# A change to a kernel

A Trainium2 kernel in raw Bass. Each change is traced through the code before it is run; then its result is given, and at the end why.

## The inputs

The reference program's inputs, by name, type and shape:

~~~text
x: float32 [4, 256, 256]
ctx_768: float32 [4, 4096, 192]
mask_BxS2_bf1: bool [4, 4096]
mask_BxS_bf1: bool [4, 256]
L0_xattn_Wq: float32 [256, 256]
L0_xattn_Wk: float32 [192, 256]
L0_xattn_Wv: float32 [192, 256]
L0_xattn_Wo: float32 [256, 256]
L0_attn_Wq: float32 [256, 512]
L0_attn_Wk: float32 [256, 512]
L0_attn_Wv: float32 [256, 512]
L0_attn_Wo: float32 [512, 256]
L0_ffn_gate_W: float32 [8, 256]
L0_ffn_gate_b: float32 [8]
L0_ffn_wi_W: float32 [1024, 256]
L0_ffn_wi_b: float32 [1024]
L0_ffn_wo_W: float32 [256, 1024]
L0_ffn_wo_b: float32 [256]
L0_ffn_lora_A: float32 [8, 4, 256]
L0_ffn_lora_B: float32 [8, 1024, 4]
L1_xattn_Wq: float32 [256, 128]
L1_xattn_Wk: float32 [192, 128]
L1_xattn_Wv: float32 [192, 256]
L1_xattn_W_film_in: float32 [256, 512]
L1_xattn_b_film_in: float32 [512]
L1_xattn_W_film_out: float32 [256, 512]
L1_xattn_b_film_out: float32 [512]
L1_xattn_g_norm_in: float32 [256]
L1_xattn_b_norm_in: float32 [256]
L1_xattn_g_norm_out: float32 [256]
L1_xattn_b_norm_out: float32 [256]
L1_xattn_g_ffn: float32 [256]
L1_xattn_b_ffn: float32 [256]
L1_xattn_W1: float32 [256, 1024]
L1_xattn_b1: float32 [1024]
L1_xattn_W2: float32 [1024, 256]
L1_xattn_b2: float32 [256]
L1_xattn_log_dt: float32 [256]
L1_xattn_A_re: float32 [256, 64]
L1_xattn_A_im: float32 [256, 64]
L1_xattn_C_re: float32 [256, 64]
L1_xattn_C_im: float32 [256, 64]
L1_xattn_D_skip: float32 [256]
L1_xattn_mod_gate: float32 []
L1_attn_Wq: float32 [256, 256]
L1_attn_bq: float32 [256]
L1_attn_Wk: float32 [256, 256]
L1_attn_bk: float32 [256]
L1_attn_Wv: float32 [256, 256]
L1_attn_bv: float32 [256]
L1_attn_Wp: float32 [256, 256]
L1_attn_bp: float32 [256]
L1_ffn_weight: float32 [256, 256]
L1_ffn_bias: float32 [256]
L1_ffn_delta_w: float32 [256, 8]
L1_ffn_delta_act: float32 [1]
~~~

## The kernel

This version passes the check below. Parts that the changes do not touch are left out, as marked.

~~~python
from contextlib import ExitStack, nullcontext
import numpy as np
import concourse.bass as bass
from concourse import mybir
F32 = mybir.dt.float32
BF16 = mybir.dt.bfloat16
I32 = mybir.dt.int32
U8 = mybir.dt.uint8
ALU = mybir.AluOpType
ACT = mybir.ActivationFunctionType
AX = mybir.AxisListType
NB, T, D, NK, CD = 4, 256, 256, 4096, 192
# ... lines 13 to 26 left out
    def up(self, key=None):
        self.n += self.step
        if key is not None:
            assert not self.counted or self.values[key] == self.n, key
            self.values[key] = self.n
        return self.sem, self.step
    def at(self, key):
        return self.sem, self.values[key] if self.counted else 1
# ... lines 35 to 38 left out
class Slots:
# ... lines 40 to 45 left out
    def take(self, key, *until, hold=False):
        n = len(self.aps)
        i = next(k % n for k in range(self.i + 1, self.i + 1 + n) if not self.held[k % n])
        free, self.until[i], self.held[i] = self.until[i], until, hold
        self.i = i
        self.where[key] = i
        return self.aps[i], free
    def release(self, key, *until):
        i = self.where[key]
        self.until[i], self.held[i] = until, False
    def at(self, key):
        return self.aps[self.where[key]]
class Mute:
# ... lines 59 to 62 left out
    max = match_replace = dma_start = wait_ge = then_inc = drain = sem_inc = none
# ... lines 64 to 68 left out
    at = [0] * n
# ... lines 70 to 85 left out
def build(nc, dr, spec, out):
    ctx = ExitStack()
    with ctx:
# ... lines 89 to 94 left out
        def dsig(name):
            return sig("d_" + name, 16)
# ... lines 97 to 100 left out
        def pack(c, name, tile=None):
            n, items = spec[name]
# ... lines 103 to 113 left out
        X = sbt(ctx, "X", [128, 2 * NB, 256])
# ... lines 115 to 122 left out
        LC, LX = dsig("const"), dsig("x")
# ... lines 124 to 155 left out
                    ins = tr(e, bv[:, dt, k * 128:k * 128 + 128], src[:, k, dt * 128:dt * 128 + 128])
            return ins
        def two(ap, a=2):
            return ap.rearrange("p (a t) -> p a t", a=a)
        def row2(v, n=256):
            return v.rearrange("p (o n) -> p o n", o=1).broadcast_to([128, 2, n])
        def load(e, name, t, S):
# ... lines 163 to 169 stand in the diff
            RT = [sbt(c, f"RT{i}", [128, 512]) for i in range(3)]
            VP = sbt(c, "VP", [128, 32, 287])
            P = [sbt(c, f"P{i}", [128, 1024]) for i in range(3)]
            QS = [sbt(c, f"QS{i}", [100, 16, 256], BF16) for i in range(2)]
            QF = [sbt(c, f"QF{i}", [128, 2, 256], BF16) for i in range(3)]
            XN = sbt(c, "XN", [128, 2, 256])
            QR = XN
# ... lines 177 to 190 left out
            MRW = sbt(c, "MRW", [4, 256])
            MB = [sbt(c, f"MB{i}", [4, 256], BF16) for i in range(3)]
            SLOT_K = [0, 0, 1, 0, 2, 1]
            SLOT_Q = [0, 1, 0, 2, 0, 1]
            ring, side = Slots(R[0:2]), Slots([R[2][:, 0:512], R[2][:, 512:1024], B2[0], B2[1]])
            KP, VPS, QP, BP, TP, OP = (sig("x0_" + n) for n in ("key_product", "value_product", "query_product", "bound_product",
                                                               "denominator", "out_product"))
            QK, PV = sig("x0_scores"), sig("x0_weighted")
            KC, EX, ASC = sig("x0_key_copy"), sig("x0_exp"), sig("x0_sum_copy")
            KD, VC, QC, BC, TC, XU = (sig("x0_" + n) for n in ("key_high", "value_copy", "query_parts", "bound", "normalised", "x_added"))
            MRS, MZ, DI = sig("x0_mask_row"), sig("x0_max_rows"), sig("x0_vector_set")
            KG, NP, GI = sig("x0_key_low"), sig("x0_root"), sig("x0_pool_set")
# ... lines 203 to 219 stand in the diff
                        jobs.append(("bound", 0, 0, (kt - 20) // 4))
                return jobs + [("max", 0, 0)]
            def ahead(b, g):
                jobs = [("slots", b, g + 1)] if g < 3 else [("slots", b + 1, 0)] if b < NB - 1 else []
                if g == 2 and b == NB - 1:
                    jobs.append(("load_hla",))
                return jobs
            def beside(b, g, kt):
                more, jobs = b < NB - 1, []
                if g == 2 and more and kt in (4, 26):
                    jobs.append(("mask", b + 1, int(kt == 26)))
                if kt == 2 and b + g > 0:
                    jobs.append(("tail", *divmod(4 * b + g - 1, 4)))
                if kt == 6 and g == 0 and b > 0:
# ... lines 234 to 241 stand in the diff
                    jobs.append(("k", b + 1, 0, (kt - 16) // 2))
                if g == 3 and more and 2 <= kt:
                    jobs.append(("v", b + 1, kt - 2))
                if kt == 24 and (g < 3 or more):
                    jobs.append(("max", *divmod(4 * b + g + 1, 4)))
                return jobs
            def tensor(e):
                def job(kind, b, *at):
                    if kind == "k":
                        tl, ch = at
                        n = chunk(b, 2 * tl, ch)
                        ps, free = side.take(("k", b, tl, ch), (KC, (b, tl, ch)))
# ... lines 254 to 260 stand in the diff
                    elif kind == "v":
                        kt = at[0]
                        n = chunk(b, 1, kt // 4)
                        ks = slice(kt % 4 * 128, kt % 4 * 128 + 128)
# ... lines 265 to 270 stand in the diff
                        mm(e, ps[:, 0:256], CT[n % 3][:, 1, ks], w["Wv"][0:96, 1, :], False, True).then_inc(*VPS.up((b, kt)))
                    elif kind == "q" and at[0] == 1:
                        ps, free = side.take(("qt", b), (QC, ("xt", b)))
                        for s, k in free:
                            e.wait_ge(*s.at(k))
                        if b == 0:
                            e.wait_ge(*LC.at("const"))
# ... lines 278 to 303 left out
                    elif kind == "out":
                        ps, free = side.take(("out", b), (XU, b))
                        for s, k in free:
                            e.wait_ge(*s.at(k))
                        e.wait_ge(*TC.at(("ot", b, 3)))
                        for k2 in range(2):
                            for g in range(4):
                                ins = mm(e, ps[:, k2 * 256:k2 * 256 + 256], OT[:, g, k2 * 128:k2 * 128 + 128], w["Wo"][:, g, :], g == 0, g == 3)
# ... lines 312 to 319 stand in the diff
                        e.reg_load(reg["pe"], FLG[b % 2][g // 2][0:1, 0:1])
                        with e.If_ne(reg["pe"], 1):
# ... lines 322 to 348 stand in the diff
                    b, g = divmod(p, 4)
                    buf = g % 2
                    for kt in range(34):
                        if kt < 32:
                            ps, free = ring.take(("s", p, kt), (EX, (p, kt)))
                            for s, k in free:
                                e.wait_ge(*s.at(k))
# ... lines 356 to 362 stand in the diff
                                ins = mm(e, ps[:, hh * 256:hh * 256 + 256], KST[buf][0:100, hh, kt * 128:kt * 128 + 128],
                                         QS[b % 2][0:100, 4 * g + hh, :], True, True)
                            ins.then_inc(*QK.up((p, kt)))
                        if kt == 0:
                            acc, acc_free = side.take(("acc", p), hold=True)
                        if kt >= 2:
                            k0 = kt - 2
# ... lines 370 to 376 left out
                            for hh in range(4):
                                h = 4 * g + hh
                                ins = mm(e, acc[32 * hh:32 * hh + 32, 0:256], VP[:, k0, 17 * h:17 * h + 32],
                                         P[k0 % 3][:, hh * 256:hh * 256 + 256], k0 == 0, k0 == 31)
                            ins.then_inc(*PV.up((p, k0)))
                        for j in beside(b, g, kt):
                            job(*j)
                    side.release(("acc", p), (ASC, (b, g)))
                job("tail", NB - 1, 3)
                job("out", NB - 1)
            def scalar(e):
                def ctx_load(n):
                    if n < 24 * NB:
                        b, i = n // 24, n % 8
                        src = dr["ctxT"][b].rearrange("(k p) n -> p k n", p=96)[:, :, i * 512:i * 512 + 512]
                        e.dma_start(CT[n % 3][:, :, :], src).then_inc(*CTL[n % 3].up(n))
                def job(kind, b, *at):
                    if kind == "mask" and at[0] == 0:
                        if b > 0:
                            e.wait_ge(*MRS.at(b - 1))
                        e.dma_start(MU[:, :], dr["m2"][b].rearrange("(a k) -> a k", k=128)).then_inc(*MUL.up(b))
                    elif kind == "k":
                        tl, ch = at
                        n = chunk(b, 2 * tl, ch)
                        m = 8 * (2 * b + tl) + ch
                        e.wait_ge(*KP.at((b, tl, ch)))
                        ctx_load(n + 3)
# ... lines 404 to 417 stand in the diff
                    job(*j)
                for p in range(4 * NB):
                    b, g = divmod(p, 4)
                    for kt in range(34):
                        if kt < 32:
                            e.wait_ge(*QK.at((p, kt)))
                            if kt >= 3:
                                e.wait_ge(*PV.at((p, kt - 3)))
                            e.activation(P[kt % 3][:, :], ring.at(("s", p, kt))[:, :], ACT.Exp).then_inc(*EX.up((p, kt)))
                        for j in beside(b, g, kt):
                            job(*j)
                    if p > 0:
                        e.wait_ge(*TC.at(("ot", *divmod(p - 1, 4))))
                    e.wait_ge(*PV.at((p, 31)))
                    acopy(e, AS[:, :], side.at(("acc", p))[:, 0:256]).then_inc(*ASC.up((b, g)))
            def vector(e):
                def job(kind, b, *at):
                    if kind == "mask" and at[0] == 1:
# ... lines 436 to 442 stand in the diff
                        m = 8 * (2 * b + tl) + ch
                        cs = slice(ch * 512, ch * 512 + 512)
                        rt = RT[m % 3]
# ... lines 446 to 452 stand in the diff
                        e.tensor_tensor(rt[:, :], rt[:, :], KS[0][:, cs], ALU.subtract).then_inc(*KD.up(m))
                    elif kind == "v":
                        kt = at[0]
                        if kt == 0:
                            e.wait_ge(*GI.at("ones"))
                        if b > 0:
                            e.wait_ge(*PV.at((4 * b - 1, kt)))
# ... lines 460 to 468 left out
                        norm_apply(e, 0, xb, XN, QC, ("xn", b))
                    elif kind == "q" and at[0] == 1:
                        e.wait_ge(*QP.at(("tr", b)))
                        e.tensor_copy(XT[:, :, :], two(side.at(("qt", b))[:, :])).then_inc(*QC.up(("xt", b)))
                    elif kind == "q" and at[0] == 2:
                        e.wait_ge(*QP.at(("q", b)))
                        e.tensor_scalar(QR[:, :, :], two(side.at(("q", b))[:, :]), 0.25, None, ALU.mult).then_inc(*QC.up(("sc", b)))
# ... lines 476 to 482 stand in the diff
                        e.wait_ge(*QC.now())
                        e.tensor_copy(QF[1][:, :, :], QR[:, :, :]).then_inc(*QC.up())
                        e.wait_ge(*QC.now())
                        e.tensor_tensor(QF[2][:, :, :], QR[:, :, :], QF[1][:, :, :], ALU.subtract).then_inc(*QC.up(("qf", b)))
                    elif kind == "bound":
                        tl, step = at
                        if step == 0:
                            e.wait_ge(*KD.now())
                            e.tensor_reduce(KMX[:, tl:tl + 1], KS[0][:, :], AX.X, ALU.max, apply_absolute_value=True).then_inc(*BC.up())
# ... lines 492 to 509 left out
                    elif kind == "max":
                        g = at[0]
                        base = 33 * (4 * b + g)
                        rs = [ring.at(("max", b, g, j)) for j in range(2)]
                        if b + g > 0:
                            e.wait_ge(*MROW.at(divmod(4 * b + g - 1, 4)))
                        for j in range(3):
                            e.memset(MB[j][:, :], 0.0).then_inc(*MZ.up())
                        e.wait_ge(*BC.at(("flg", b, g // 2)))
                        if "dve" not in reg:
                            reg["dve"] = e.alloc_register("max_flag_dve")
                        e.reg_load(reg["dve"], FLG[b % 2][g // 2][0:1, 0:1])
                        e.wait_ge(*MZ.now())
                        with e.If_ne(reg["dve"], 1):
                            for u in range(32):
                                e.wait_ge(s_gp, base + u + 1)
                                e.tensor_reduce(MX[:, u // 4, u % 4:u % 4 + 1], rs[u % 2][:, :], AX.X, ALU.max).then_inc(s_gd, 1)
# ... lines 527 to 533 stand in the diff
                            e.tensor_tensor(MRW[:, :], MRW[:, :], MB[0][:, :], ALU.subtract)
                            e.drain()
                            e.tensor_copy(MB[1][:, :], MRW[:, :])
                            e.drain()
# ... lines 538 to 544 stand in the diff
                        e.wait_ge(*TP.at((b, g)))
                        e.reciprocal(RC[:, :], side.at(("tail", b, g))[:, 0:256]).then_inc(*TC.up(("rc", b, g)))
                        e.wait_ge(*TC.now())
                        if b > 0 and g == 0:
                            e.wait_ge(*OP.at(b - 1))
                        e.tensor_tensor(OT[:, g, :], AS[:, :], RC[:, :], ALU.mult).then_inc(*TC.up(("ot", b, g)))
                    elif kind == "out":
                        xb = xrows(b)
                        e.wait_ge(*OP.at(b))
                        e.tensor_tensor(xb, two(side.at(("out", b))[:, :]), xb, ALU.add).then_inc(*XU.up(b))
                e.memset(NEG[:, :], -1.0).then_inc(*DI.up())
                e.memset(ONE[:, :], 1.0).then_inc(*DI.up("rows"))
                for j in begin():
                    job(*j)
                for p in range(4 * NB):
                    for kt in range(34):
                        for j in beside(*divmod(p, 4), kt):
# ... lines 562 to 575 stand in the diff
                        tl, ch = at
                        m = 8 * (2 * b + tl) + ch
                        cs = slice(ch * 512, ch * 512 + 512)
                        rt = RT[m % 3]
# ... lines 580 to 586 stand in the diff
                        e.tensor_tensor(KS[2][:, cs], rt[:, :], KS[1][:, cs], ALU.subtract).then_inc(*KG.up(m))
                    elif kind == "q" and at[0] == 0:
                        if b == 0:
# ... lines 590 to 611 stand in the diff
                            e.wait_ge(*QK.at((p - 2, 31)))
                        if g < 2:
# ... lines 614 to 632 stand in the diff
                        e.dma_start(KST[i][r:r + 1, :, :].rearrange("o h k -> o (h k)").rearrange("o (a k) -> o a k", k=128),
                                    NEG[:, :]).then_inc(*KDMA[i].up())
                    e.dma_start(QS[i][96:97, :, :].rearrange("o h k -> o (h k)").rearrange("o (a k) -> o a k", k=128),
                                ONE[:, :]).then_inc(*ONES.up(i))
                for j in begin():
                    job(*j)
                for p in range(4 * NB):
                    for j in ahead(*divmod(p, 4)):
                        job(*j)
            return dict(tensor=tensor, vector=vector, scalar=scalar, gpsimd=gpsimd, sync=sync, slots=(ring, side))
        def stage_hla(c):
# ... lines 644 to 653 left out
            M, V, S, NP, GZ = sig("hla_product"), sig("hla_masked"), sig("hla_copy"), sig("hla_root"), sig("hla_zero")
            DA, DM = w["DA"], w["DM"]
            order = woven([29] * NB, lag=2)
# ... lines 657 to 664 left out
            def tensor(e):
# ... lines 666 to 676 left out
                def heads(nm, b, i, lhs, r0, r1, *until):
# ... lines 678 to 680 left out
                    for j in range(4):
                        cj = slice(128 * i + 32 * j, 128 * i + 32 * j + 32)
                        mm(e, ps[32 * j:32 * j + 32, 0:256], lhs[:, 0, cj], r0[:, j, :], True, False)
# ... lines 684 to 846 left out
            return dict(tensor=tensor, vector=vector, scalar=scalar, gpsimd=gpsimd, sync=sync, slots=(ring, bank))
        def key_projection(c, w, KS, bank):
            CT = [sbt(c, f"CT{i}", [96, 2, 256]) for i in range(4)]
            RT = [sbt(c, f"RT{i}", [128, 256]) for i in range(4)]
            def k_load(e, b, ch):
                if b + ch // 4 > 0:
                    pb, pch = (b, ch - 4) if ch >= 4 else (b - 1, ch + 12)
                    e.wait_ge(*KM1.at((pb, pch)))
                src = dr["ctxT"][b].rearrange("(k p) n -> p k n", p=96)[:, :, ch * 256:ch * 256 + 256]
# ... lines 856 to 864 left out
            def scalar(e, b, c4, free=()):
                for ch in range(4 * c4, min(4 * c4 + 4, 16)):
# ... lines 867 to 871 left out
                    acopy(e, KS[0][:, cs], ps[:, 0:256])
# ... lines 873 to 875 left out
            def vector(e, b, c4, free=()):
                for ch in range(4 * c4 - 4, 4 * c4):
# ... lines 878 to 884 left out
                    e.tensor_tensor(rt[:, :], rt[:, :], KS[0][:, cs], ALU.subtract).then_inc(*KV1.up())
                    e.wait_ge(*KV1.now())
                    e.tensor_copy(KS[1][:, cs], rt[:, :]).then_inc(*KV1.up())
                    e.wait_ge(*KV1.now())
                    e.tensor_tensor(KS[2][:, cs], rt[:, :], KS[1][:, cs], ALU.subtract).then_inc(*KV1.up((b, ch)))
# ... lines 890 to 896 left out
        def stage_moe(c, x1a):
# ... lines 898 to 908 left out
            zs = ["dt", "pr", "pi", "er", "co", "si", "t0", "t1", "nr", "ni", "cr", "ci", "den", "dr", "di", "w1", "w2"]
# ... lines 910 to 913 left out
            M, V, S, NP, GZ, LW = sig("moe_product"), sig("moe_vector"), sig("moe_inter"), sig("moe_root"), sig("moe_zero"), dsig("w_moe")
            W4, V4, S4, G4, M4 = dsig("w_s4d"), sig("s4d_vector"), sig("s4d_function"), sig("s4d_outer"), sig("s4d_kernel")
            s4_steps = 4 + 5 + 6 + 1
            order = woven([15, 15, s4_steps, 6], depth=4)
            def jobs():
# ... lines 919 to 941 left out
            plan = jobs()
# ... lines 943 to 948 left out
            def tensor(e):
                for kind, *at in plan:
# ... lines 951 to 963 left out
                    elif kind == "moe":
# ... lines 965 to 972 left out
                        elif s == 2:
# ... lines 974 to 976 left out
                            if b == 0:
                                e.wait_ge(*LW.at("moe"))
# ... lines 979 to 1063 left out
            def vector(e):
# ... lines 1065 to 1085 left out
                for kind, *at in plan:
                    if kind == "keys":
                        keys["vector"](e, *at)
                    elif kind == "s4d" and at[0] == "setup":
# ... lines 1090 to 1109 left out
                        elif at[1] == 2:
# ... lines 1111 to 1117 left out
                            step("dr", z["t0"], z["t1"], ALU.add)
# ... lines 1119 to 1121 left out
                            step("dr", z["dr"], z["den"], ALU.mult)
                            step("di", z["di"], z["den"], ALU.mult)
                        else:
                            e.wait_ge(*V4.now())
                            e.tensor_copy(Z["w1"][0:64, :], Z["dr"][0:64, :]).then_inc(*V4.up())
                            e.tensor_scalar(Z["w1"][64:128, :], Z["di"][64:128, :], -1.0, None, ALU.mult).then_inc(*V4.up())
                            e.tensor_scalar(Z["w2"][0:64, :], Z["di"][0:64, :], -1.0, None, ALU.mult).then_inc(*V4.up())
                            e.tensor_scalar(Z["w2"][64:128, :], Z["dr"][64:128, :], -1.0, None, ALU.mult).then_inc(*V4.up("w2"))
# ... lines 1130 to 1156 left out
                    elif kind == "moe":
# ... lines 1158 to 1164 left out
                        elif s == 2:
                            if b == 0:
                                e.wait_ge(*LW.at("moe"))
# ... lines 1168 to 1217 left out
            def sync(e):
                load(e, "x1a", x1a[0], LA)
                load(e, "moe", t_moe, LW)
                load(e, "s4d", t_s4, W4)
# ... lines 1222 to 1228 left out
            return dict(tensor=tensor, vector=vector, scalar=scalar, gpsimd=gpsimd, sync=sync, slots=(ring, bank))
        def stage_x1a(c, x1a):
            w = x1a[1]
            ring, bank = Slots(R[0:2]), Slots([B2[0], B2[1], R[2][:, 0:512], R[2][:, 512:1024]])
            KS = [OV[:, 2048 * i:2048 * i + 2048].bitcast(BF16) for i in range(3)]
            keys = key_projection(c, w, KS, bank)
            CN = [sbt(c, f"CN{i}", [128, 4, 192]) for i in range(2)]
            KST = sbt(c, "KST", [97, 2, NK], BF16)
# ... lines 1237 to 1240 left out
            QS = [sbt(c, f"QS{i}", [97, 4, 2, 256], BF16) for i in range(2)]
            QF = sbt(c, "QF", [128, 3, 256], BF16)
            MV = sbt(c, "MV", [128, 2 * NB, 2])
            RSD = sbt(c, "RSD", [128, 2 * NB])
# ... lines 1245 to 1258 left out
            items = [(b, h, k) for b in range(NB) for h in range(4) for k in range(2)]
# ... lines 1260 to 1262 left out
            LM1, MUL, QD = dsig("text_mask"), dsig("x1_mask"), [dsig(f"x1_q{h}") for h in range(4)]
            CNL = [dsig(f"cn{i}") for i in range(2)]
            reg = held
            def jobs():
                plan, beside = [("mask", 0), ("slots", 0), ("q", 0, 0), ("q", 0, 1), ("q", 0, 2), ("s1", 0)], []
# ... lines 1268 to 1277 left out
                for i in range(NI + 2):
                    b, h, k = items[i] if i < NI else (NB, 0, 0)
                    if i + 1 < NI:
                        if items[i + 1][2] == 0:
                            plan.append(("slots", i + 1))
                        plan.append(("s1", i + 1))
                    if b < NB - 1 and (h, k) == (2, 1):
# ... lines 1285 to 1297 left out
                    if b < NB - 1 and (h, k) == (2, 1):
                        plan.append(("mask", b + 1))
                    if 0 < b < NB - 1 and (h, k) == (1, 1):
# ... lines 1301 to 1306 left out
            plan = jobs()
# ... lines 1308 to 1334 left out
            def tensor(e):
                for kind, *at in plan:
# ... lines 1337 to 1354 left out
                    elif kind == "s1":
                        i = at[0]
                        b, h, k = items[i]
                        for c4 in range(4):
# ... lines 1359 to 1364 left out
                            for i2 in range(2):
                                ks = slice(c4 * 1024 + i2 * 512, c4 * 1024 + i2 * 512 + 512)
                                o = ps[:, i2 * 512:i2 * 512 + 512]
                                mm(e, o, QS[b % 2][0:97, h, 0, k * 128:k * 128 + 128], KST[0:97, 0, ks], True, False)
                                ins = mm(e, o, QS[b % 2][0:96, h, 1, k * 128:k * 128 + 128], KST[0:96, 1, ks], False, True)
# ... lines 1370 to 1377 left out
                    elif kind == "s3":
                        bank.release(("f", at[0]), (V, ("fi", at[0])))
                    elif kind == "s4":
# ... lines 1381 to 1408 left out
                        if s == 3:
                            for j in js:
                                bank.release(("acc", j), (S, ("cs", j)))
            def scalar(e):
                for kind, *at in plan:
# ... lines 1414 to 1439 left out
                    elif kind == "s4":
                        js, s = at
                        b = items[js[0]][0]
                        for what, g4 in s4_parts(js, s):
# ... lines 1444 to 1447 left out
                            src = dr["ctxn"][b].rearrange("(g p) d -> p g d", p=128)[:, g4 * 4:g4 * 4 + 4, :]
# ... lines 1449 to 1461 left out
            def vector(e):
                e.wait_ge(*LM1.at("m1"))
                e.tensor_copy(M1F[:, :], M1U[:, :]).then_inc(*QV.up("m1"))
                for a in range(2 * NB):
                    e.bn_stats(BST[:, a, :], X[:, a, :]).then_inc(*QV.up())
                e.wait_ge(*QV.now())
                for a in range(2 * NB):
# ... lines 1469 to 1471 left out
                for i in range(2):
                    e.memset(QS[i][96:97, :, :, :], 1.0).then_inc(*QV.up())
                    e.wait_ge(*QV.now())
                    e.memset(QS[i][96:97, :, 1, :], 0.0).then_inc(*QV.up(("rows", i)))
                for kind, *at in plan:
# ... lines 1477 to 1485 left out
                    elif kind == "q":
                        b, s = at
                        if s == 0:
                            if b == 0:
                                e.wait_ge(*G.at("rs"))
# ... lines 1491 to 1496 left out
                        elif s == 2:
# ... lines 1498 to 1501 left out
                            e.tensor_copy(QF[:, 0, :], QR).then_inc(*QV.up())
                            e.wait_ge(*QV.now())
                            e.tensor_tensor(QR, QR, QF[:, 0, :], ALU.subtract).then_inc(*QV.up())
                            e.wait_ge(*QV.now())
                            e.tensor_copy(QF[:, 1, :], QR).then_inc(*QV.up())
                            e.wait_ge(*QV.now())
                            e.tensor_tensor(QF[:, 2, :], QR, QF[:, 1, :], ALU.subtract).then_inc(*QV.up(("qf", b)))
# ... lines 1509 to 1565 left out
            def gpsimd(e):
                e.wait_ge(*QV.at("ve"))
                e.tensor_tensor(RSD[:, :], RSD[:, :], cst["nhalf"][:, 0:1].broadcast_to([128, 2 * NB]), ALU.pow).then_inc(*G.up("rs"))
# ... lines 1569 to 1583 left out
            def sync(e):
                def k_slots(i):
                    b, h, k = items[i]
                    e.wait_ge(*KC1.at((b, 15)))
                    e.wait_ge(*KV1.at((b, 15)))
                    if i > 0:
                        e.wait_ge(*M.at(("s", i - 1, 3)))
                    for a in range(2):
                        for s in range(3):
                            e.dma_start(KST[32 * s:32 * s + 32, a, :], KS[KA[a][s]][32 * h:32 * h + 32, :]).then_inc(*KSD.up(i if a + s == 3 else None))
                        if a == 0:
                            if h == 0:
                                e.wait_ge(*MRV.at(b))
                            e.dma_start(KST[96:97, 0, :].rearrange("o (a k) -> o a k", k=128), MR[:, :]).then_inc(*KSD.up())
                e.dma_start(M1U[:, :], dr["m1"]).then_inc(*LM1.up("m1"))
                for kind, *at in plan:
                    if kind == "keys":
                        keys["sync"](e, *at)
                    elif kind == "mask":
# ... lines 1603 to 1605 left out
                        e.dma_start(MU[:, :], dr["m2"][b].rearrange("(a k) -> a k", k=128)).then_inc(*MUL.up(b))
                    elif kind == "slots":
                        k_slots(at[0])
                    elif kind == "q" and at[1] == 2:
# ... lines 1610 to 1613 left out
                        for h in range(4):
                            for s in range(3):
                                src = QF[32 * h:32 * h + 32, s:s + 2, :] if s < 2 else QF[32 * h:32 * h + 32, 0:1, :].broadcast_to([32, 2, 256])
                                e.dma_start(QS[b % 2][32 * s:32 * s + 32, h, :, :], src).then_inc(*QD[h].up(b if s == 2 else None))
                    elif kind == "load_x1b":
                        e.wait_ge(*KSD.at(items.index((NB - 1, 3, 0))))
                        load(e, "x1b", OV[:, 0:spec["x1b"][0]], LB)
            return dict(tensor=tensor, vector=vector, scalar=scalar, gpsimd=gpsimd, sync=sync, slots=(ring, bank))
        def stage_x1b(c, late):
# ... lines 1623 to 1633 left out
            M, V, S, G, LC1 = sig("x1b_product"), sig("x1b_vector"), sig("x1b_copy"), sig("x1b_pool"), dsig("w_x1c")
            order = woven([14] * NB)
            re, im = slice(0, 2), slice(2, 4)
            def tensor(e):
# ... lines 1638 to 1644 left out
                for b, s in order:
                    i = b % 2
                    u, CT2, CTT, YF, HN, HT, IT = (nb[nm, i] for nm in ("u", "CT2", "CTT", "YF", "HN", "HT", "IT"))
                    if s == 0:
# ... lines 1649 to 1659 left out
                        for dt in range(2):
                            for kc in range(2):
                                ins = mm(e, ps[:, dt * 256:dt * 256 + 256], w["Wv"][0:96, kc, dt * 128:dt * 128 + 128], CTT[0:96, kc, :], kc == 0, kc == 1)
# ... lines 1663 to 1817 left out
            def gpsimd(e):
                for b, s in order:
                    i = b % 2
                    FI, FO, u, CT2, XF, YF = (nb[nm, i] for nm in ("FI", "FO", "u", "CT2", "XF", "YF"))
                    if s in (0, 1, 7, 12):
                        q = (0, 1, 7, 12).index(s)
                        e.wait_ge(*V.at((f"ve{q}", b)))
                        norm_root(e, i).then_inc(*G.up((f"rs{q}", b)))
# ... lines 1826 to 1839 left out
            def sync(e):
                load(e, "x1c", t_x1c, LC1)
                for nm, (t, _) in late.items():
                    load(e, nm, t, LL[nm])
            return dict(tensor=tensor, vector=vector, scalar=scalar, gpsimd=gpsimd, sync=sync, slots=(ring, bank))
        def stage_a1(c, views):
# ... lines 1846 to 1855 left out
            M, V, S, NP, GZ = sig("a1_product"), sig("a1_vector"), sig("a1_copy"), sig("a1_root"), sig("a1_zero")
            order = woven([38] * NB, lag=2)
# ... lines 1858 to 1863 left out
            def tensor(e):
# ... lines 1865 to 1880 left out
                for b, s in order:
# ... lines 1882 to 1911 left out
                    elif step == "v":
# ... lines 1913 to 1915 left out
                        for k2 in range(2):
                            for kc in range(2):
                                ins = mm(e, ps[:, k2 * 512:k2 * 512 + 512], XT[:, kc, k2 * 128:k2 * 128 + 128], w["Wv"][:, kc, :], kc == 0, kc == 1)
# ... lines 1919 to 2010 left out
                        e.tensor_tensor(KT[:, :, :], Q1[:, :, :], Q2[:, :, :], ALU.add).then_inc(*V.up(("kt", b)))
# ... lines 2012 to 2043 left out
            return dict(tensor=tensor, vector=vector, scalar=scalar, gpsimd=gpsimd, sync=sync, slots=(ring, bank))
        def stage_q(c, views):
# ... lines 2046 to 2048 left out
            for i in range(NB):
# ... lines 2050 to 2055 left out
            M, V, S, NP = sig("q_product"), sig("q_vector"), sig("q_copy"), sig("q_root")
            order = [("w", s) for s in range(1, 5)] + woven([6] * NB, depth=NB)
# ... lines 2058 to 2162 left out
            def sync(e):
                for b in range(NB):
                    e.wait_ge(*NP.at(("x", b)))
                    e.dma_start(dram_rows(out[b]), xrows(b)).then_inc(*LO.up(b))
                e.wait_ge(*LO.at(NB - 1))
            return dict(tensor=tensor, vector=vector, scalar=scalar, gpsimd=gpsimd, sync=sync, slots=(ring, bank))
        LH, LA, LB, LO = dsig("w_hla"), dsig("w_x1a"), dsig("w_x1b"), dsig("out")
        LL = {nm: dsig("w_" + nm) for nm in ("a1", "qf")}
        KM1, KC1, KV1, KSD, KLD = sig("x1_key_product"), sig("x1_key_copy"), sig("x1_key_low"), dsig("x1_k_slots"), dsig("kernel")
        CT1 = [dsig(f"x1_ct{i}") for i in range(4)]
        OV = sbt(ctx, "OV", [128, 6144])
# ... lines 2174 to 2182 left out
        CS = sbt(ctx, "CS", [128, 2 * NB, 192])
# ... lines 2184 to 2221 left out
        for st in stages:
            for slots in st["slots"]:
                slots.restart()
# ... lines 2225 to 2231 left out
def host_layout(I):
# ... lines 2233 to 2281 left out
    packs["x0"] = dict(Wq=rows(I["L0_xattn_Wq"], 128), Wk=rows(I["L0_xattn_Wk"], 96), Wv=rows(I["L0_xattn_Wv"], 96),
                       Wo=rows(padrows(I["L0_xattn_Wo"]), 128), E17=E17, B16=B16)
    packs["hla"] = dict(Wq=rows(I["L0_attn_Wq"], 128), Wk=rows(I["L0_attn_Wk"], 128), Wv=rows(I["L0_attn_Wv"], 128),
# ... lines 2285 to 2293 left out
    x1 = {k: I["L1_xattn_" + k] for k in ("Wq", "Wk", "Wv", "W_film_in", "b_film_in", "W_film_out", "b_film_out", "g_norm_in",
# ... lines 2295 to 2297 left out
    packs["x1b"] = dict(Wv=rows(x1["Wv"], 96), fin=rows(x1["W_film_in"], 128), finb=bcast(x1["b_film_in"]),
# ... lines 2299 to 2303 left out
    a1 = {k: I["L1_attn_" + k] for k in ("Wq", "bq", "Wk", "bk", "Wv", "bv", "Wp", "bp")}
    bv1 = padheads(a1["bv"].reshape(1, 256))
    bv1[0, 16::32] = 1.0
    packs["a1"] = dict(Wq=rows(padheads(a1["Wq"]), 128), Wqs=rows(padheads(a1["Wq"][:, swap]), 128), Wk=rows(padheads(a1["Wk"]), 128),
                       Wks=rows(padheads(a1["Wk"][:, swap]), 128), Wv=rows(padheads(a1["Wv"]), 128), Wp=rows(padrows(a1["Wp"]), 128),
# ... lines 2309 to 2313 left out
    arrays, spec = {}, {}
    for name, items in packs.items():
# ... lines 2316 to 2322 left out
        spec[name] = (off, views)
# ... lines 2324 to 2328 left out
    return arrays, spec
def kernel(**inputs):
    import concourse.bacc as _bacc
    from concourse.bass_utils import run_bass_kernel_spmd as _run
    arrays, spec = host_layout({k: np.asarray(v) for k, v in inputs.items()})
    nc = _bacc.Bacc("TRN2", target_bir_lowering=False, num_devices=1)
    dr = {k: nc.dram_tensor("in_" + k, a.shape, mybir.dt.from_np(a.dtype), kind="ExternalInput").ap() for k, a in arrays.items()}
    out = nc.dram_tensor("out_x", (NB, T, D), F32, kind="ExternalOutput").ap()
    build(nc, dr, spec, out)
    r = _run(nc, [{"in_" + k: a for k, a in arrays.items()}], core_ids=[0])
    return r.results[0]["out_x"]
~~~

## The check

Each version is built for the chip and then run in the instruction-level simulator with its race detector on. The run must end, and the outputs must be finite and agree with the reference within bounds. A version can fail by a data race, a semaphore race, a deadlock, NaN or inf, wrong values, a read of memory that it has not written, or a refusal by the build. The simulator fills memory that was never written with NaN and refuses most reads of bytes that still belong to an earlier tile.

## Change 1, to the kernel above

~~~diff
--- before.py
+++ after.py
@@ -163,7 +163,7 @@
             e.dma_start(t[:, :], dr["pk_" + name]).then_inc(*S.up(name))
         def stage_x0(c):
             tw, w = pack(c, "x0")
-            LW = dsig("w_x0")
+            LW, LWQ = dsig("w_x0"), dsig("w_x0_keys")
             CT = [sbt(c, f"CT{i}", [96, 2, 512]) for i in range(3)]
             KST = [sbt(c, f"KST{i}", [100, 4, NK], BF16) for i in range(2)]
             KS = [OV[:, 2048 * i:2048 * i + 2048].bitcast(BF16) for i in range(3)]
@@ -203,17 +203,17 @@
             CTL = [dsig(f"ct{i}") for i in range(3)]
             MUL, QSL, MROW = dsig("mask"), [dsig("q_slots_first"), dsig("q_slots")], dsig("max_rows")
             KDMA, ONES = [dsig("k_slots0"), dsig("k_slots1")], dsig("ones")
+            KDP = [dsig("k_slots_pool0"), dsig("k_slots_pool1")]
             s_gp, s_gd = sig("x0_max_tensor").sem, sig("x0_max_vector").sem
             reg = held
             def chunk(b, part, i):
                 return 24 * b + 8 * part + i
             def begin():
                 jobs = [("mask", 0, 0), ("q", 0, 0), ("k", 0, 0, 0), ("mask", 0, 1), ("q", 0, 1), ("k", 0, 0, 1)]
-                for r in range(2, 11):
-                    jobs.append(("q", 0, r))
-                    if r < 8:
-                        jobs.append(("k", 0, 0, r))
+                jobs.append(("q", 0, 2))
+                jobs += [("k", 0, 0, r) for r in range(2, 8)]
                 jobs.append(("slots", 0, 0))
+                jobs += [("q", 0, r) for r in range(3, 11)]
                 for kt in range(32):
                     jobs.append(("v", 0, kt))
                     if kt in (20, 24, 28):
@@ -234,8 +234,8 @@
                     jobs.append(("out", b - 1))
                 if kt in (5, 12, 18) and (g == 1 or g == 3 and more):
                     jobs.append(("bound", b + (g == 3), int(g == 1), (5, 12, 18).index(kt)))
-                if g == 0 and 6 <= kt <= 20 and kt % 2 == 0:
-                    jobs.append(("k", b, 1, (kt - 6) // 2))
+                if g == 0 and 16 <= kt <= 30 and kt % 2 == 0:
+                    jobs.append(("k", b, 1, (kt - 16) // 2))
                 if g == 1 and more and kt <= 20 and kt % 2 == 0:
                     jobs.append(("q", b + 1, kt // 2))
                 if g == 2 and more and 16 <= kt <= 30 and kt % 2 == 0:
@@ -254,7 +254,7 @@
                         for s, k in free:
                             e.wait_ge(*s.at(k))
                         if n == 0:
-                            e.wait_ge(*LW.at("x0"))
+                            e.wait_ge(*LWQ.at("qk"))
                         e.wait_ge(*CTL[n % 3].at(n))
                         mm(e, ps[:, :], w["Wk"][0:96, 0, tl * 128:tl * 128 + 128], CT[n % 3][:, 0, :], True, False)
                         mm(e, ps[:, :], w["Wk"][0:96, 1, tl * 128:tl * 128 + 128], CT[n % 3][:, 1, :], False, True).then_inc(*KP.up((b, tl, ch)))
@@ -265,6 +265,8 @@
                         ps, free = side.take(("v", b, kt), (VC, (b, kt)))
                         for s, k in free:
                             e.wait_ge(*s.at(k))
+                        if b == 0 and kt == 0:
+                            e.wait_ge(*LW.at("x0"))
                         if kt % 4 == 0:
                             e.wait_ge(*CTL[n % 3].at(n))
                         mm(e, ps[:, 0:256], CT[n % 3][:, 0, ks], w["Wv"][0:96, 0, :], True, False)
@@ -312,8 +314,8 @@
                         ins.then_inc(*OP.up(b))
                     elif kind == "max":
                         g, buf, qs = at[0], at[0] % 2, QS[b % 2]
-                        base = 33 * (4 * b + g)
-                        taken = [ring.take(("max", b, g, j), (MZ, (b, g))) for j in range(2)]
+                        base, done = 33 * (4 * b + g), 34 * (4 * b + g)
+                        taken = [ring.take(("max", b, g, j)) for j in range(2)]
                         e.wait_ge(*BC.at(("flg", b, g // 2)))
                         if "pe" not in reg:
                             reg["pe"] = e.alloc_register("max_flag_pe")
@@ -322,27 +324,31 @@
                             for j, (_, free) in enumerate(taken):
                                 for s, k in free:
                                     e.wait_ge(*s.at(k))
-                            e.wait_ge(*QSL[min(b, 1)].at(b))
+                            e.wait_ge(*QSL[1].at((b, 7)))
+                            if b == 0:
+                                e.wait_ge(*QSL[0].at((0, 3)))
                             e.wait_ge(*ONES.at(1))
                             e.wait_ge(*KDMA[buf].at((b, g)))
+                            e.wait_ge(*KDP[buf].at((b, g)))
                             for u in range(32):
                                 q8, c4 = u // 4, u % 4
                                 qt, hh = q8 // 4, q8 % 4
                                 if u >= 2:
-                                    e.wait_ge(s_gd, base + u - 1)
+                                    e.wait_ge(s_gd, done + u - 1)
                                 for i in range(2):
                                     ks = slice(c4 * 1024 + i * 512, c4 * 1024 + i * 512 + 512)
                                     ins = mm(e, taken[u % 2][0][:, i * 512:i * 512 + 512], qs[0:97, 4 * g + hh, qt * 128:qt * 128 + 128],
                                              KST[buf][0:97, hh, ks], True, True)
                                 ins.then_inc(s_gp, 1)
-                            e.wait_ge(s_gd, base + 33)
+                            e.wait_ge(s_gd, done + 33)
                             for qt in range(2):
                                 ins = e.transpose(taken[0][0][0:4, qt * 128:qt * 128 + 128], M8[:, qt * 4:qt * 4 + 4], ident)
                             ins.then_inc(s_gp, 1)
+                            e.wait_ge(s_gd, done + 34)
                         with e.If_ne(reg["pe"], 0):
                             e.sem_inc(s_gp, 33)
                         for j, (_, free) in enumerate(taken):
-                            ring.release(("max", b, g, j), (MZ, (b, g)), *free)
+                            ring.release(("max", b, g, j), *free)
                 for j in begin():
                     job(*j)
                 for p in range(4 * NB):
@@ -356,7 +362,10 @@
                             if kt == 0:
                                 e.wait_ge(*MROW.at((b, g)))
                                 e.wait_ge(*KDMA[buf].at((b, g)))
-                                e.wait_ge(*QSL[min(b, 1)].at(b))
+                                e.wait_ge(*KDP[buf].at((b, g)))
+                                e.wait_ge(*QSL[1].at((b, 7)))
+                                if b == 0:
+                                    e.wait_ge(*QSL[0].at((0, 3)))
                                 if p == 0:
                                     e.wait_ge(*ONES.at(1))
                             for hh in range(4):
@@ -404,14 +413,11 @@
                         if m >= 3:
                             e.wait_ge(*KG.at(m - 3))
                         acopy(e, RT[m % 3][:, :], side.at(("k", b, tl, ch))[:, :]).then_inc(*KC.up((b, tl, ch)))
+                    elif kind == "q" and b == 0 and 3 <= at[0] < 7:
+                        q_slots(e, 0, at[0] - 3, QSL[0])
                     elif kind == "v" and at[0] % 4 == 3:
                         e.wait_ge(*VPS.at((b, at[0])))
                         ctx_load(chunk(b, 1, at[0] // 4) + 3)
-                    elif kind == "max":
-                        g = at[0]
-                        e.wait_ge(*MZ.at((b, g)))
-                        for j in range(3):
-                            e.dma_start(QS[b % 2][97 + j:98 + j, 4 * g:4 * g + 4, :], MB[j][:, :]).then_inc(*MROW.up((b, g) if j == 2 else None))
                 for n in range(3):
                     ctx_load(n)
                 for j in begin():
@@ -436,7 +442,9 @@
                         e.wait_ge(*MUL.at(b))
                         if b > 0:
                             e.wait_ge(*KDMA[0].at((b - 1, 0)))
+                            e.wait_ge(*KDP[0].at((b - 1, 0)))
                             e.wait_ge(*KDMA[1].at((b - 1, 1)))
+                            e.wait_ge(*KDP[1].at((b - 1, 1)))
                         e.tensor_scalar(MR[:, :], MU[:, :], -1.0, BIG0, ALU.add, ALU.mult).then_inc(*MRS.up(b))
                     elif kind == "k":
                         tl, ch = at
@@ -446,7 +454,9 @@
                         if ch == 0 and b + tl > 0:
                             pb, g0 = (b, 0) if tl == 1 else (b - 1, 2)
                             e.wait_ge(*KDMA[0].at((pb, g0)))
+                            e.wait_ge(*KDP[0].at((pb, g0)))
                             e.wait_ge(*KDMA[1].at((pb, g0 + 1)))
+                            e.wait_ge(*KDP[1].at((pb, g0 + 1)))
                         e.wait_ge(*KC.at((b, tl, ch)))
                         e.tensor_copy(KS[0][:, cs], rt[:, :]).then_inc(*KD.up())
                         e.wait_ge(*KD.now())
@@ -476,7 +486,9 @@
                         e.wait_ge(*QC.now())
                         e.tensor_reduce(QMX[:, :], QR[:, :, :], AX.X, ALU.max, apply_absolute_value=True).then_inc(*QC.up(("qmx", b)))
                         if b > 0:
-                            e.wait_ge(*QSL[min(b - 1, 1)].at(b - 1))
+                            e.wait_ge(*QSL[1].at((b - 1, 7)))
+                            if b == 1:
+                                e.wait_ge(*QSL[0].at((0, 3)))
                         e.tensor_copy(QF[0][:, :, :], QR[:, :, :]).then_inc(*QC.up())
                         e.wait_ge(*QC.now())
                         e.tensor_tensor(QR[:, :, :], QR[:, :, :], QF[0][:, :, :], ALU.subtract).then_inc(*QC.up())
@@ -527,7 +539,7 @@
                             e.drain()
                             e.tensor_reduce(M8[:, :], MX[:, :, :], AX.X, ALU.max).then_inc(s_gd, 1)
                             e.wait_ge(s_gp, base + 33)
-                            e.tensor_copy(MRW[:, :], rs[0][0:4, 0:256])
+                            e.tensor_copy(MRW[:, :], rs[0][0:4, 0:256]).then_inc(s_gd, 1)
                             e.drain()
                             e.tensor_copy(MB[0][:, :], MRW[:, :])
                             e.drain()
@@ -538,7 +550,7 @@
                             e.tensor_tensor(MB[2][:, :], MRW[:, :], MB[1][:, :], ALU.subtract)
                             e.drain()
                         with e.If_ne(reg["dve"], 0):
-                            e.sem_inc(s_gd, 33)
+                            e.sem_inc(s_gd, 34)
                         e.memset(BW[0:1, 5:6], 0.0).then_inc(*MZ.up((b, g)))
                     elif kind == "tail":
                         g = at[0]
@@ -562,14 +574,14 @@
                             job(*j)
                 job("tail", NB - 1, 3)
                 job("out", NB - 1)
-            def q_slots(e, b, h8):
-                if h8 == 0:
+            def q_slots(e, b, h8, S):
+                if h8 % 4 == 0:
                     e.wait_ge(*QC.at(("qf", b)))
                     if b >= 2:
                         e.wait_ge(*QK.at((4 * b - 5, 31)))
                 for s in range(6):
                     e.dma_start(QS[b % 2][16 * s:16 * s + 16, h8:16:8, :],
-                                QF[SLOT_Q[s]][16 * h8:16 * h8 + 16, :, :]).then_inc(*QSL[min(b, 1)].up(b if h8 == 7 and s == 5 else None))
+                                QF[SLOT_Q[s]][16 * h8:16 * h8 + 16, :, :]).then_inc(*S.up((b, h8) if s == 5 else None))
             def gpsimd(e):
                 def job(kind, b, *at):
                     if kind == "k":
@@ -580,7 +592,9 @@
                         if ch == 0 and b + tl > 0:
                             pb, g0 = (b, 0) if tl == 1 else (b - 1, 2)
                             e.wait_ge(*KDMA[0].at((pb, g0)))
+                            e.wait_ge(*KDP[0].at((pb, g0)))
                             e.wait_ge(*KDMA[1].at((pb, g0 + 1)))
+                            e.wait_ge(*KDP[1].at((pb, g0 + 1)))
                         e.wait_ge(*KD.at(m))
                         e.tensor_copy(KS[1][:, cs], rt[:, :]).then_inc(*KG.up())
                         e.wait_ge(*KG.now())
@@ -590,22 +604,40 @@
                             e.wait_ge(*LC.at("const"))
                         e.wait_ge(*QC.at(("ve", b)))
                         norm_root(e, 0).then_inc(*NP.up(b))
-                    elif kind == "q" and at[0] >= 3 and b > 0:
-                        q_slots(e, b, at[0] - 3)
+                    elif kind == "q" and at[0] >= (3 if b > 0 else 7):
+                        q_slots(e, b, at[0] - 3, QSL[1])
+                    elif kind == "slots":
+                        k_slots(e, b, at[0], (2, 3), KDP)
+                    elif kind == "max":
+                        g = at[0]
+                        e.wait_ge(*MZ.at((b, g)))
+                        for j in range(3):
+                            e.dma_start(QS[b % 2][97 + j:98 + j, 4 * g:4 * g + 4, :], MB[j][:, :]).then_inc(*MROW.up((b, g) if j == 2 else None))
                 e.memset(VP[:, :, :], 0.0).then_inc(*GI.up())
                 e.wait_ge(*GI.now())
                 e.memset(VP[:, :, 0:272].rearrange("p k (h d) -> p k h d", d=17)[:, :, :, 16], 1.0).then_inc(*GI.up("ones"))
                 for j in begin():
                     job(*j)
                 for p in range(4 * NB):
+                    for j in ahead(*divmod(p, 4)):
+                        if j[0] == "slots":
+                            job(*j)
                     for kt in range(34):
                         for j in beside(*divmod(p, 4), kt):
                             job(*j)
+            def k_slots(e, b, g, hs, S):
+                buf = g % 2
+                if 4 * b + g >= 2:
+                    e.wait_ge(*QK.at((4 * b + g - 2, 31)))
+                e.wait_ge(*KG.at(8 * (2 * b + g // 2) + 7))
+                for hh in hs:
+                    r0 = 16 * ((4 * g + hh) % 8)
+                    for s in range(6):
+                        e.dma_start(KST[buf][16 * s:16 * s + 16, hh, :],
+                                    KS[SLOT_K[s]][r0:r0 + 16, :]).then_inc(*S[buf].up((b, g) if hh == hs[-1] and s == 5 else None))
             def sync(e):
                 def job(kind, *at):
-                    if kind == "q" and at[0] == 0 and at[1] >= 3:
-                        q_slots(e, 0, at[1] - 3)
-                    elif kind == "slots":
+                    if kind == "slots":
                         b, g = at
                         buf, p = g % 2, 4 * b + g
                         if p >= 2:
@@ -614,19 +646,18 @@
                             e.wait_ge(*MRS.at(b))
                             for hh in range(4):
                                 e.dma_start(KST[buf][96:97, hh, :].rearrange("o (a k) -> o a k", k=128), MR[:, :]).then_inc(*KDMA[buf].up())
-                        e.wait_ge(*KG.at(8 * (2 * b + g // 2) + 7))
-                        for hh in range(4):
-                            r0 = 16 * ((4 * g + hh) % 8)
-                            for s in range(6):
-                                e.dma_start(KST[buf][16 * s:16 * s + 16, hh, :],
-                                            KS[SLOT_K[s]][r0:r0 + 16, :]).then_inc(*KDMA[buf].up((b, g) if hh == 3 and s == 5 else None))
+                        k_slots(e, b, g, (0, 1), KDMA)
                     elif kind == "load_hla":
                         e.wait_ge(*KDMA[0].at((NB - 1, 2)))
+                        e.wait_ge(*KDP[0].at((NB - 1, 2)))
                         e.wait_ge(*KDMA[1].at((NB - 1, 3)))
+                        e.wait_ge(*KDP[1].at((NB - 1, 3)))
                         load(e, "hla", OV[:, 0:spec["hla"][0]], LH)
+                nq = spec["x0"][1]["Wv"][0]
+                e.dma_start(tw[:, 0:nq], dr["pk_x0"][:, 0:nq]).then_inc(*LWQ.up("qk"))
                 load(e, "const", t_const, LC)
                 e.dma_start(X[:, :, :], dr["x"].rearrange("(a p) d -> p a d", p=128)).then_inc(*LX.up("x"))
-                load(e, "x0", tw, LW)
+                e.dma_start(tw[:, nq:], dr["pk_x0"][:, nq:]).then_inc(*LW.up("x0"))
                 e.wait_ge(*DI.at("rows"))
                 for i in range(2):
                     for r in range(97, 100):
~~~

### Trace

1. Hunks in diff order.
 - `LWQ` is added beside `LW`, and `KDP[0..1]` beside `KDMA`.
 - `begin()` puts six `k` jobs and `slots` ahead of `q` 3..10.
 - `beside()` moves `k(b,1,ch)` from kt 6..20 to 16..30.
 - Tensor: `k` waits `LWQ`; `v` waits `LW`. `max` takes ring slots without an `MZ` guard, counts `s_gd` in 34s, ends on `done + 34`, and waits `KDP` and both `QSL`. Scores get the same waits.
 - Scalar: gains `q_slots` h8 0..3 for b=0; loses the `MROW` DMAs.
 - Vector: `KDP`/`QSL` waits, and an `s_gd` increment on the `MRW` copy.
 - Gpsimd: `q_slots` h8 4..7 for b=0, key slots hh 2,3, and the `MROW` DMAs.
 - Sync: hh 0,1, the `load_hla` waits, and `tw` loaded in two parts.

2. Split weights. `tw[:, 0:nq]` raises `LWQ`, the rest raises `LW`. The pack order is `Wq`, `Wk`, `Wv`, `Wo`, `E17`, `B16`, so `nq`, if it is the column offset of `Wv`, covers exactly `Wq` and `Wk`. Does anything read past `nq` before `LW`? The first `k` job (n=0) waits `LWQ` and precedes `("q",0,1)` and `("q",0,2)` on TensorE. `v` (0,0) waits `LW` before `Wv`. `bound`, `tail` and `out`, the natural users of the other parts, come at kt 20 or later. The bodies of the later `q` jobs and the layout of the views are left out; nothing printed contradicts the split.

3. Ring guard in `max`. Without `(MZ,(b,g))`, can TensorE overwrite a bank VectorE still reads?
 - Taken branch: VectorE raises `s_gd` for 32 reductions, 1 for `M8`, and 1 for `tensor_copy(MRW, rs[0][0:4, 0:256])`, which makes 34. TensorE waits `done+1` at u=2, `done+30` at u=31, `done+33` before the transpose and `done+34` after it. The last read of `rs[1]` is u=31, below `done+33`; the last of `rs[0]` is number 34. Both are finished before TensorE leaves.
 - Skipped branch: VectorE adds 34 and touches no bank. The release carries `*free`, so at kt=24 the two slots keep `(EX,(p,23))` and `(EX,(p,24))`, and the next score matmul still waits ScalarE.
 Both paths are covered.

4. Counters. For p=0 `done`=0, for p=1 `done`=34, for p=15 `done`=510. `s_gp` stays at 33: 32 products plus the transpose, or `sem_inc(s_gp, 33)`. Could TensorE enter `max` p+1 while VectorE is in `max` p? Scores at kt=0 wait `MROW.at((b, g))`, whose DMA follows `MZ(b,g)`, so it could not. Could VectorE run ahead? Only through a skipped branch, where TensorE waits on nothing of `s_gd`. In both cases the counts are consistent.

5. `MROW` on gpsimd. It waits `MZ.at((b, g))`, raised by a VectorE memset after the drains behind `MB[0..2]`. VectorE waits the previous `MROW` before clearing `MB`, so DMAs of two rounds are never in flight on the semaphore together. `MB` and `QS` are SBUF, BF16 to BF16, legal for a gpsimd DMA. The overwritten `QS[b % 2]` rows 97..99 were last read in batch b-2, and gpsimd has already waited `QK.at((4b-5,31))` in `q_slots`.

6. Query slots. For b=0 ScalarE issues h8 0..3, 24 DMAs, so `QSL[0]` reaches 384 at (0,3). Gpsimd issues 4..7, since `at[0] >= 7` gives h8=4 first, and 4 % 4 is 0, so it waits `("qf",0)`. `QSL[1]` reaches 384 at (0,7), 1152 at (1,7) and 2688 at (3,7). Can DMAs of b=1 meet the 384 wait? They follow `("qf",1)`, and VectorE waits `QSL[1]` (0,7) and, for b=1, `QSL[0]` (0,3) before rewriting `QF[0]`. The Trainium skill's page on DMA warns that in-flight transfers sharing one semaphore can meet a wait early; this ordering keeps the batches apart. TensorE waits both before reading `QS[0]`.

7. Key slots. Sync does hh 0,1 into `KDMA`, gpsimd hh 2,3 into `KDP`: together hh 0..3, six slot copies each, with r0 as before. Each semaphore has one issuing queue. Reuse of a `KST` buffer waits `QK.at((p-2,31))`, which TensorE reaches only after waiting both semaphores for p-2. That also separates rounds on `KDP[buf]`. Source order: gpsimd waits `KG` for chunk 7, raised after `KS[2]`; `KS[0]` is ordered through `KD(m)`. DMA reads therefore have landed sources.

8. Reuse of `KS`. `k(b,1,0)` on VectorE and gpsimd waits `KDMA` and `KDP` for (b,0) and (b,1). `k(b+1,0,0)` waits (b,2) and (b,3). `load_hla` waits all four keys of the last pair before overwriting `OV`. `MR` rewriting also has its `KDMA` waits. No reader is dropped.

9. Does gpsimd, now blocking more, close a cycle? Begin: `slots(0,0)` needs `KG(7)`, after the eight `k` jobs now placed before it. Loop p=4, g=0: `slots(1,1)` waits `QK(3,31)`; nothing in p=3 on TensorE needs a gpsimd job of p=4. At kt=16 `k(1,1,0)` needs `KDP[1]` (1,1), issued in `ahead` on the same queue earlier. At kt=24 gpsimd runs `k` ch 4, then `max`; TensorE and VectorE hold the same order, and the key slots and query slots that `max` needs are already issued. At kt=30 `k(b,1,7)` finishes, and at g=1 `slots(b,2)` waits it. For g=3, `slots(b+1,0)` waits `KG` of `k(b+1,0,7)`, finished at g=2 kt=30. Last, p=15: no `ahead` job and no next `max`.

10. The moved `k(b,1)` jobs. `bound(b,1)` is at g=1 kt 5, after kt 30 of g=0. Chunk order stays parts 0, 1, 2, so `CT[n % 3]` loads keep order. `side` has four slots, one held by `acc`; `k` frees its slot through `KC`, whose `KG(m-3)` lies earlier in gpsimd order. `KC` still guards `RT[m % 3]`. No stall forms.

11. ScalarE's new branch: `q` jobs 3..6 wait `("qf",0)`, from `("q",0,2)` on VectorE, which precedes them in the plan and needs only TensorE's product. ScalarE DMAs use SBUF on both sides without a cast. Three more semaphores are added; the total is left out.

12. Weighing: the riskiest new access is the score matmul into a ring bank after `max` without `MZ`; it is closed by `e.wait_ge(s_gd, done + 34)` with the `then_inc(s_gd, 1)` on the `MRW` copy. No fault follows from the printed lines. The residue is the unseen view layout and the semaphore total. The forecast is that the version passes.

Verdict before the run: it passes the check (chance of passing: 85 in 100).

### Result

The version passed the check. It also gave the right result on a Trainium2 chip.

## Why change 1 passed

A near version failed with a semaphore race:

~~~text
SemaphoreRace: PE (I-53) waits for semaphore $121 d_w_x0 >= 16, which can be met by SP (I-25029) (incremented it to 16) and also by SP (I-25032) (incremented it to 32): on hardware the wait may pass after either.
~~~

From that version to this one:

~~~diff
--- before.py
+++ after.py
@@ -164,5 +164,5 @@
         def stage_x0(c):
             tw, w = pack(c, "x0")
-            LW = dsig("w_x0")
+            LW, LWQ = dsig("w_x0"), dsig("w_x0_keys")
             CT = [sbt(c, f"CT{i}", [96, 2, 512]) for i in range(3)]
             KST = [sbt(c, f"KST{i}", [100, 4, NK], BF16) for i in range(2)]
@@ -255,5 +255,5 @@
                             e.wait_ge(*s.at(k))
                         if n == 0:
-                            e.wait_ge(*LW.at("qk"))
+                            e.wait_ge(*LWQ.at("qk"))
                         e.wait_ge(*CTL[n % 3].at(n))
                         mm(e, ps[:, :], w["Wk"][0:96, 0, tl * 128:tl * 128 + 128], CT[n % 3][:, 0, :], True, False)
@@ -655,5 +655,5 @@
                         load(e, "hla", OV[:, 0:spec["hla"][0]], LH)
                 nq = spec["x0"][1]["Wv"][0]
-                e.dma_start(tw[:, 0:nq], dr["pk_x0"][:, 0:nq]).then_inc(*LW.up("qk"))
+                e.dma_start(tw[:, 0:nq], dr["pk_x0"][:, 0:nq]).then_inc(*LWQ.up("qk"))
                 load(e, "const", t_const, LC)
                 e.dma_start(X[:, :, :], dr["x"].rearrange("(a p) d -> p a d", p=128)).then_inc(*LX.up("x"))
~~~

The weak place is the split load of `tw`. Sync issues two transfers: `tw[:, 0:nq]`, then, behind `const` and `X`, `tw[:, nq:]`. Nothing waits between them, so both can be in flight when TensorE reaches its first `k` job. The version holds because the halves have separate semaphores: `LWQ` receives only the first transfer's 16 and `LW` only the second's. So `e.wait_ge(*LWQ.at("qk"))` can be met only by the bytes that `w["Wk"]` needs.

The near version put both on `LW`. The message names the wait `d_w_x0 >= 16` on PE (I-53) and two SP increments, I-25029 to 16 and I-25032 to 32. These are the two `tw` loads: `d_w_x0` is `LW`, they are the only printed lines of the near version that raise it, and their ids leave room for the two loads issued between them.

The deciding rule is in the message: a wait must not be meetable by either of two unordered increments. The Trainium skill's DMA page gives the physical cause: each engine posts its own +1, and on HWDGE the remaining 16 − k are posted at once, so the later transfer can fill the earlier one's count. On a chip the near version could read `Wk` or `Wq` before they land (not run).

The dropped `MZ` guard is covered by `e.wait_ge(s_gd, done + 34)`.

The trace in hindsight. The forecast was right. Step 2 decides the near version's fault, but only in part: it records that `tw[:, 0:nq]` raises `LWQ` and the rest `LW`, yet never asks whether one semaphore would do. Steps 5, 6 and 7 ask whether transfers of different rounds can be in flight together on `MROW`, `QSL` and `KDP`; the same question is not put to `LW`.

One false detail in step 2: `tail` and `out` "come at kt 20 or later". They stand at `kt == 2` and `kt == 6` of the main loop; only the first `bound` is at 20. All follow the `LW` wait in `begin()`, so the conclusion stands.

Steps 3 and 4 recount correctly: 32 + 1 + 1 = 34, and 510 at p=15. So do step 6's 384, 1152 and 2688.

Step 2's view layout and step 11's semaphore total rested on left-out lines; the result settles both.

To carry over. When one load is split into two DMAs so that a consumer can start on the first part, check that the early wait's semaphore receives no increment from the second part while both can be in flight; placing both on one issuing queue does not order their completions.
